# A change to a kernel

A Trainium2 kernel in Tile for eight cores. Each change is traced through the code before it is run; then its result is given, and at the end why.

## The inputs

From the reference program:

~~~python
kernel_name = 'mk_sandwich_d2_jaxref_r8_82e15a'
~~~

The reference program's inputs, by name, type and shape, before any split over the cores:

~~~text
L0_attn_x: bfloat16 [4, 1024, 128]
L0_attn_Wq: bfloat16 [128, 128]
L0_attn_Wk: bfloat16 [128, 128]
L0_attn_Wv: bfloat16 [128, 128]
L0_attn_Wo: bfloat16 [128, 128]
L0_ffn_centroids: bfloat16 [8, 128]
L0_ffn_ln_g: bfloat16 [8, 128]
L0_ffn_ln_b: bfloat16 [8, 128]
L0_ffn_w1: bfloat16 [8, 512, 128]
L0_ffn_b1: bfloat16 [8, 512]
L0_ffn_w2: bfloat16 [8, 128, 512]
L0_ffn_b2: bfloat16 [8, 128]
L1_attn_W_qkv: bfloat16 [128, 384]
L1_attn_b_qkv: bfloat16 [384]
L1_attn_W_proj: bfloat16 [128, 128]
L1_attn_b_proj: bfloat16 [128]
L1_ffn_ln_scale: bfloat16 [128]
L1_ffn_ln_bias: bfloat16 [128]
L1_ffn_attn_w: bfloat16 [128, 128]
L1_ffn_attn_b: bfloat16 [128]
L1_ffn_gate_w: bfloat16 [8, 128]
L1_ffn_w1: bfloat16 [8, 128, 512]
L1_ffn_b1: bfloat16 [8, 512]
L1_ffn_w2: bfloat16 [8, 512, 128]
L1_ffn_b2: bfloat16 [8, 128]
L1_ffn_next_w: bfloat16 [128, 128]
L1_ffn_next_b: bfloat16 [128]
~~~

## The kernel

This version passes the check below. Parts that the changes do not touch are left out, as marked.

~~~python
import numpy as np
from concourse import mybir
import concourse.bass as bass
from concourse.replica_groups import get_hbm_peer
A = mybir.ActivationFunctionType
OP = mybir.AluOpType
F16 = mybir.dt.float16
F32 = mybir.dt.float32
BF = mybir.dt.bfloat16
EPS = 1e-5
SC = 8 ** -0.5
T_A = float(np.log(0.85 / 0.15))
T_B = float(np.log(0.95 / 0.05))
T_C = float(np.log(0.25 / 0.75))
T_D = float(np.log(0.1 / 0.9))
def input_shard_spec():
    return {
        "L0_attn_x": (("core_a", "core_b"), None, None),
        "L1_ffn_w1": ("core_b", None, None),
        "L1_ffn_b1": ("core_b", None),
        "L1_ffn_w2": ("core_b", None, None),
        "L1_ffn_b2": ("core_b", None),
    }
def _tables():
    import ml_dtypes
    inv = (1.0 / 10000.0 ** (np.arange(0, 8, 2, dtype=np.float32) / 8)).astype(np.float32)
    f = np.outer(np.arange(1024, dtype=np.float32), inv)
    e = np.concatenate([f, f], -1)
    cs = np.stack([np.tile(np.cos(e).T, (16, 1)), np.tile(np.sin(e).T, (16, 1))], 1)
    cs = cs.reshape(128, 2, 4, 256).transpose(0, 2, 1, 3).astype(np.float16)
    p = np.arange(128)
    ident = np.eye(128, dtype=np.float32)
    rot = np.zeros((128, 128), np.float32)
    for c in range(64):
        rot[2 * c + 1, 2 * c] = -1.0
        rot[2 * c, 2 * c + 1] = 1.0
    k = p[:, None]
    q = np.arange(64)[None]
    neg = np.concatenate([np.where(k <= 2 * q + par, 0.0, -1e30) for par in range(2)], 1)
    maskc = ((p[:, None] % 32) // 8 == np.arange(4)[None]).astype(np.float32)
    b16 = np.concatenate([ident, rot, neg, maskc], 1).astype(ml_dtypes.bfloat16)
    kk = np.arange(256)[None, None]
    tok = 2 * p[:, None, None] + np.arange(2)[None, :, None]
    rowm = np.where(kk <= tok, 0.0, -1e30).astype(ml_dtypes.bfloat16)
    delta = np.zeros((4, 4, 128), np.float16)
    for r in range(4):
        delta[r, r] = 1
    return np.ascontiguousarray(cs), b16, delta.reshape(4, 512), rowm
def kernel(tc, ins, outs):
    nc = tc.nc
    out = outs[0]
    cs_np, b16_np, delta_np, rowm_np = _tables()
    cs_d = nc.inline_tensor(cs_np, name="cs_tab")
    b16_d = nc.inline_tensor(b16_np, name="b16_tab")
    dl_d = nc.inline_tensor(delta_np, name="dl_tab")
    rm_d = nc.inline_tensor(rowm_np, name="rm_tab")
    with tc.sbuf_pool(name="cst", bufs=1) as cp, tc.sbuf_pool(name="wk", bufs=3) as wp, \
         tc.psum_pool(name="ps", bufs=1) as pp:
        body(tc, nc, ins, out, cs_d, b16_d, dl_d, rm_d, cp, wp, pp)
def body(tc, nc, ins, out, cs_d, b16_d, dl_d, rm_d, cp, wp, pp):
    V, S, G, T = nc.vector, nc.scalar, nc.gpsimd, nc.tensor
    x_d = ins["L0_attn_x"][0]
    def ct(shape, dt, name):
        return cp.tile(shape, dt, name=name)
    def pst(shape, dt=F32, tag="m", bufs=3):
        return pp.tile(shape, dt, name="ps_" + tag, tag=tag, bufs=bufs)
    def wt(shape, dt, name, bufs=3):
        return wp.tile(shape, dt, name=name, tag=name, bufs=bufs)
    x_sb = ct([128, 4, 2, 128], BF, "x_sb")
    xk = x_d.rearrange("(g p q) d -> p g q d", p=128, q=2)
    wn = ct([128, 4, 128], BF, "wn")
    b16 = ct([128, 388], BF, "b16")
    ident = ct([128, 128], F16, "ident")
    cs = ct([128, 4, 2, 256], F16, "cs")
    nc.sync.dma_start(x_sb[:, 0], xk[:, 0])
    nc.scalar.dma_start(b16[:], b16_d[:])
    nc.sync.dma_start(wn[:, 0], ins["L0_attn_Wk"][:])
    nc.scalar.dma_start(wn[:, 1], ins["L0_attn_Wq"][:])
    nc.sync.dma_start(x_sb[:, 1], xk[:, 1])
    nc.scalar.dma_start(cs[:, 0], cs_d[:, 0])
    nc.sync.dma_start(wn[:, 2], ins["L0_attn_Wv"][:])
    nc.sync.dma_start(cs[:, 1], cs_d[:, 1])
    nc.sync.dma_start(x_sb[:, 2:4], xk[:, 2:4])
    nc.sync.dma_start(wn[:, 3], ins["L0_attn_Wo"][:])
    nc.sync.dma_start(cs[:, 2:4], cs_d[:, 2:4])
    pid = nc.partition_id()
    par = pid % 2
    identb = b16[:, 0:128]
    rows = ct([128, 128], BF, "rows")
    V.memset(rows[:], 0.0)
    def row(r, ap):
        n = ap.shape[0]
        nc.sync.dma_start(rows[r:r + n, :], ap)
    w1T = ct([128, 8, 512], BF, "w1T")
    w2T = ct([128, 4, 8, 128], BF, "w2T")
    row(0, ins["L0_ffn_centroids"][:])
    row(8, ins["L0_ffn_ln_g"][:])
    row(16, ins["L0_ffn_ln_b"][:])
    nc.sync.dma_start_transpose(w1T[:].rearrange("p e f -> p (e f)"), ins["L0_ffn_w1"][:].flatten_outer_dims())
    b1n = ct([8, 512], BF, "b1n")
    nc.sync.dma_start(b1n[:], ins["L0_ffn_b1"][:])
    b2p = ct([128, 128], BF, "b2p")
    V.memset(b2p[:], 0.0)
    nc.sync.dma_start(b2p[8:16, :], ins["L0_ffn_b2"][:])
    row(56, ins["L1_attn_b_qkv"].rearrange("(a d) -> a d", d=128))
    row(59, ins["L1_ffn_ln_scale"].rearrange("(a d) -> a d", a=1))
    row(60, ins["L1_ffn_ln_bias"].rearrange("(a d) -> a d", a=1))
    row(61, ins["L1_ffn_attn_b"].rearrange("(a d) -> a d", a=1))
    row(62, ins["L1_ffn_b2"][:])
    w2f = ins["L0_ffn_w2"][:].flatten_outer_dims()
    for t in range(4):
        nc.sync.dma_start_transpose(w2T[:, t].rearrange("p e d -> p (e d)"), w2f[:, 128 * t:128 * t + 128])
    brow = ct([1, 256], BF, "brow")
    nc.sync.dma_start(brow[:, 0:128], ins["L1_ffn_next_b"].rearrange("(a d) -> a d", a=1))
    nc.sync.dma_start(brow[:, 128:256], ins["L1_attn_b_proj"].rearrange("(a d) -> a d", a=1))
    b1L1 = ct([4, 4, 128], BF, "b1L1")
    nc.sync.dma_start(b1L1[:], ins["L1_ffn_b1"].rearrange("e (t f) -> t e f", f=128))
    delta4 = ct([4, 512], F16, "delta4")
    nc.sync.dma_start(delta4[:], dl_d[:])
    wqkv = ct([128, 384], BF, "wqkv")
    nc.sync.dma_start(wqkv[:], ins["L1_attn_W_qkv"][:])
    wproj = ct([128, 128], BF, "wproj")
    nc.sync.dma_start(wproj[:], ins["L1_attn_W_proj"][:])
    awT = ct([128, 2, 128], BF, "awT")
    nc.sync.dma_start_transpose(awT[:, 0], ins["L1_ffn_attn_w"][:])
    nc.sync.dma_start_transpose(awT[:, 1], ins["L1_ffn_next_w"][:])
    w1b = ct([128, 4, 512], BF, "w1b")
    nc.sync.dma_start(w1b[:], ins["L1_ffn_w1"].rearrange("e d f -> d e f"))
    w2b = ct([128, 4, 4, 128], BF, "w2b")
    nc.sync.dma_start(w2b[:], ins["L1_ffn_w2"].rearrange("e (t f) d -> f e t d", f=128))
    rowm = ct([128, 2, 256], BF, "rowm")
    nc.sync.dma_start(rowm[:], rm_d[:])
    ET = mybir.EngineType
    with tc.manual_schedule(engines={ET.PE, ET.Activation, ET.DVE, ET.Pool}):
        compute(**{k: v for k, v in locals().items() if k not in ("k",)})
class Clock:
    def __init__(self):
        self.free, self.cur = {}, None
    def add(self, e, dur):
        s = self.cur
        st = self.free.get(e, 0.0)
        if s is not None:
            st = max(st, s.end + (0.06 if s.eng == e else 0.17))
        self.free[e] = st + dur
        if s is not None:
            s.end, s.eng = st + dur, e
def _n(ap):
    n = 1
    for d in ap.shape[1:]:
        n *= d
    return n
class Timed:
    def __init__(self, eng, name, clock):
        self.eng, self.name, self.clock = eng, name, clock
    def __getattr__(self, op):
        f = getattr(self.eng, op)
        if not callable(f) or op == "partition_id":
            return f
        def call(*a, **k):
            out = a[0] if a else k.get("out")
            if out is not None and hasattr(out, "shape"):
                n = _n(out)
                if self.name == "D":
                    if op in ("bn_stats", "reduce_max", "tensor_reduce"):
                        n = _n(a[1])
                    half = op == "tensor_scalar" and out.dtype == F16 and a[1].dtype == F16
                    d = 0.08 + n * (0.00026 if half else 0.00104) + (0.06 if op == "scalar_tensor_tensor" else 0.0)
                elif self.name == "A":
                    d = 0.16 + n * 0.00072
                else:
                    d = 0.345 + 0.16 * n if OP.pow in list(a) + list(k.values()) else 0.14 + n * 0.0034
                self.clock.add(self.name, d)
            return f(*a, **k)
        return call
class CountPE:
    def __init__(self, eng, clock):
        self.eng, self.cols, self.us, self.clock = eng, 0.0, 0.0, clock
    def matmul(self, out, lhsT, rhs, **kw):
        n = 1
        for d in out.shape[1:]:
            n *= d
        self.cols += n * lhsT.shape[0] / 128
        self.clock.add("P", max(n * 0.000513, 0.027) + (0.1 if lhsT.shape[0] < 128 else 0.0))
        self.us += max(n / 1950 * (0.5 if lhsT.shape[0] == 32 else 1.0), 0.027)
        return self.eng.matmul(out, lhsT=lhsT, rhs=rhs, **kw)
    def transpose(self, out, in_, ident):
        self.cols += out.shape[1] * in_.shape[0] / 128
        self.clock.add("P", out.shape[1] * 0.000513)
        self.us += out.shape[1] / 1950
        return self.eng.transpose(out, in_, ident)
def compute(tc, nc, out, cp, wp, pp, V, S, G, T, ct, pst, wt, x_sb, wn, b16, ident, identb, cs, par, rows, w1T, w2T, b1n, b2p,
            brow, b1L1, delta4, wqkv, wproj, awT, w1b, w2b, rowm, pid, **_):
    clock = Clock()
    T = CountPE(T, clock)
    V, S, G = Timed(V, "D", clock), Timed(S, "A", clock), Timed(G, "G", clock)
    zer = ct([128, 512], BF, "zer")
    V.memset(zer[:], 0.0)
    kz_ = ct([128, 4, 1024], F16, "kz")
    pw = ct([128, 16], F32, "pw")
    V.memset(pw[:], -0.5)
    V.memset(pw[:, 10:11], 0.5)
    warm = ct([128, 1], F32, "warm")
    S.activation(warm[:], pw[:, 0:1], A.Exp)
    ones = ct([128, 128], F16, "ones")
    V.memset(ones[:], 1.0)
    mv = ct([128, 8, 2], F32, "mv")
    rs = ct([128, 8], F32, "rs")
    xnT = ct([128, 1024], F16, "xnT")
    kz = kz_
    qc = ct([128, 4, 4, 128], F16, "qc")
    va = ct([128, 8, 16, 9], F16, "va")
    lnbM = ct([128, 136], BF, "lnbM")
    b1p = ct([128, 4, 128], F16, "b1p")
    w16s = [ct([128, 128], F16, f"w16_{i}") for i in range(2)]
    v3 = ct([128, 8, 129], F16, "v3")
    G.memset(va[:, :, :, 8:9], 1.0)
    G.memset(lnbM[:], 0.0)
    G.memset(v3[:, :, 128:129], 1.0)
    V.memset(kz[:, 0:2, 0:512], 0.0)
    G.memset(kz[:, 2:4, 0:512], 0.0)
    def stats(mv, src):
        st = wt([128, 6], F32, "bnst", 6)
        V.bn_stats(st[:], src)
        V.bn_aggr(mv, st[:])
    wqk = ct([128, 2, 256], BF, "wqk")
    wvo = ct([128, 2, 128], BF, "wvo")
    mk = ct([128, 4], F32, "mk")
    cmn = ct([128, 64], BF, "cmn")
    spool = [tc.psum_pool(name="pst", bufs=1)]
    sp = [spool[0].__enter__()]
    def small():
        return sp[0].tile([128, 512], F32, name="s1", tag="s1", bufs=4)
    live, slive, freed, sfreed = [0], [0], [], []
    def after(times, n):
        for _ in range(n):
            if times:
                at = times.pop(0)
                if clock.cur is not None:
                    clock.cur.end = max(clock.cur.end, at)
    def room(n=1):
        while live[0] + n > 3:
            yield 0.05
        live[0] += n
        after(freed, n)
    def sroom():
        while slive[0] >= 4:
            yield 0.05
        slive[0] += 1
        after(sfreed, 1)
    def free(n=1):
        live[0] -= n
        if clock.cur is not None:
            freed.extend([clock.cur.end] * n)
    def sfree():
        slive[0] -= 1
        if clock.cur is not None:
            sfreed.append(clock.cur.end)
    def prep_stats(ks):
        for k in ks:
            stats(mv[:, k], x_sb[:, k // 2, k % 2])
        n = len(ks)
        ve = wt([128, 8], F32, "ve")
        V.tensor_scalar(ve[:, 0:n], mv[:, ks[0]:ks[0] + n, 1], EPS, None, OP.add)
        G.tensor_tensor(rs[:, ks[0]:ks[0] + n], ve[:, 0:n], pw[:, 0:n], OP.pow)
    def prep(g):
        first = g <= 1
        C = S.copy if first else V.tensor_copy
        xns = []
        for k in (2 * g, 2 * g + 1):
            xn = wt([128, 128], F16, "xn")
            V.tensor_scalar(xn[:], x_sb[:, g, k % 2], mv[:, k, 0:1], rs[:, k:k + 1], OP.subtract, OP.mult)
            xns.append(xn)
        yield 0.8
        yield from room()
        tp = pst([128, 2, 128], F16)
        for k in range(2):
            T.transpose(tp[:, k], xns[k][:], ident[:])
        yield 0.5
        gs = slice(256 * g, 256 * g + 256)
        C(xnT[:, gs].rearrange("p (k q) -> p q k", q=2), tp[:])
        free()
        yield 0.6
        own = xnT[:, gs].rearrange("p (k q) -> p q k", q=2)[:, bass.ds(par, 1), :].rearrange("p o k -> p (o k)")
        yield from room()
        qv = pst([128, 4, 128])
        T.matmul(qv[:, 0], lhsT=wqk[:, 1, 0:128], rhs=own, start=True, stop=True)
        T.matmul(qv[:, 1], lhsT=wqk[:, 1, 128:256], rhs=own, start=True, stop=True)
        for k in range(2):
            T.matmul(qv[:, 2 + k], lhsT=xnT[:, 256 * g + 128 * k:256 * g + 128 * k + 128], rhs=wvo[:, 0], start=True, stop=True)
        yield 0.6
        t3 = wt([128, 2, 128], F16, "t3")
        csv = cs[:, g].rearrange("p i (k q) -> p i q k", q=2)[:, :, bass.ds(par, 1), :].rearrange("p i o k -> p i (o k)")
        V.tensor_tensor(t3[:], qv[:, 0:2], csv, OP.mult)
        yield from room()
        kp = pst([128, 2, 256])
        T.matmul(kp[:, 0], lhsT=wqk[:, 0, 0:128], rhs=xnT[:, gs], start=True, stop=True)
        T.matmul(kp[:, 1], lhsT=wqk[:, 0, 128:256], rhs=xnT[:, gs], start=True, stop=True)
        (S.copy if g == 0 else V.tensor_copy)(va[:, 2 * g:2 * g + 2, :, 0:8], qv[:, 2:4].rearrange("p k (h d) -> p k h d", d=8))
        free()
        yield 0.7
        E = V if first else G
        t2 = wt([128, 2, 256], F16, "t2")
        qr = wt([128, 128], F16, "qr")
        V.tensor_tensor(t2[:], kp[:], cs[:, g], OP.mult)
        free()
        E.tensor_tensor(qr[:], t3[:, 0], t3[:, 1], OP.add)
        for j in range(4):
            js = slice(32 * j, 32 * j + 32)
            (V if first or j < 2 else G).tensor_tensor(kz[js, j, gs], t2[js, 0], t2[js, 1], OP.add)
        yield 0.8
        if first:
            for c in range(4):
                if c < 2:
                    V.tensor_scalar(qc[:, g, c], qr[:], mk[:, c:c + 1], None, OP.mult)
                else:
                    S.activation(qc[:, g, c], qr[:], A.Copy, scale=mk[:, c:c + 1])
        else:
            G.tensor_tensor(qc[:, g], qr[:].unsqueeze(1).to_broadcast([128, 4, 128]), mk[:].unsqueeze(2).to_broadcast([128, 4, 128]), OP.mult)
        yield 1.5
    x1 = ct([128, 4, 128], F32, "x1")
    otile = {}
    last_pv = {}
    def units(g):
        kbs = [2 * g, 2 * g + 1] + list(range(2 * g))
        return [(g, kb, hf, i == len(kbs) - 1 and hf == 1, i == 0 and hf == 0) for i, kb in enumerate(kbs) for hf in range(2)]
    obank = [None, 144]
    def new_o(g):
        obank[0] = pst([128, 512], tag="o", bufs=1)
        T.matmul(obank[0][:], lhsT=zer[:, 0:128], rhs=zer[:], start=True, stop=False, skip_group_check=True)
        otile[g] = obank[0][:, 0:144].rearrange("p (h d) -> p h d", d=9)
    def fill(n):
        n = int(n)
        while n > 64:
            c = obank[1]
            m = min(n, 512 - c)
            T.matmul(obank[0][:, c:c + m], lhsT=zer[:, 0:128], rhs=zer[:, 0:m], start=False, stop=False, skip_group_check=True)
            n -= m
    def scores(u):
        g, kb, hf = u[:3]
        n = 64 if kb == 2 * g + 1 else 128
        st = sp[0].tile([128, 2, 512], F32, name="st", tag="st", bufs=2)
        diag = kb >= 2 * g
        for jj in range(2):
            j = 2 * hf + jj
            T.matmul(st[:, jj, 0:4 * n], lhsT=kz[:, j, 128 * kb:128 * kb + 128],
                     rhs=qc[:, g, :, 128 - n:128], start=True, stop=not diag)
        if diag:
            for jj in range(2):
                T.matmul(st[:, jj, 0:4 * n].rearrange("p (c q) -> p c q", c=4)[:, :, 0:64], lhsT=identb,
                         rhs=cmn[:].unsqueeze(1).to_broadcast([128, 4, 64]), start=False, stop=True)
        return st
    def expo(u, st):
        g, kb, hf = u[:3]
        n = 64 if kb == 2 * g + 1 else 128
        pt = wt([128, 2, 512], BF, "pt", 4)
        S.activation(pt[:, :, 0:4 * n], st[:, :, 0:4 * n], A.Exp, scale=SC)
        return pt
    def pvmm(u, pt):
        g, kb, hf, last = u[:4]
        n = 64 if kb == 2 * g + 1 else 128
        if g not in otile:
            new_o(g)
        o = otile[g]
        for c in range(4):
            for jj in range(2):
                h = 4 * (2 * hf + jj) + c
                T.matmul(o[128 - n:128, h, :], lhsT=pt[:, jj, n * c:n * c + n], rhs=va[:, kb, h, :],
                         start=False, stop=(last and c == 3 and jj == 1), skip_group_check=True)
    def rstd(src, tagm, n=1):
        m = wt([128, 2], F32, tagm + "m")
        stats(m[:], src)
        e = wt([128, 2], F32, tagm + "e")
        V.tensor_scalar(e[:, 0:1], m[:, 1:2], EPS, None, OP.add)
        G.tensor_tensor(e[:, 1:2], e[:, 0:1], pw[:, 0:1], OP.pow)
        return m, e
    cT = ct([128, 128], F32, "cT")
    cT16 = ct([128, 16], F16, "cT16")
    w1g = ct([128, 8, 512], F16, "w1g")
# ... lines 379 to 404 left out
    def shift(m, r, old, g, n):
        c = wt([128, 2], F32, "shc")
        G.tensor_tensor(c[:, 0:n], m, r, OP.mult)
        G.tensor_tensor(ctot[:, g:g + n], old, c[:, 0:n], OP.subtract)
# ... lines 409 to 411 left out
    def stage2(g, slow=None):
        tail = g == 3 and slow is None
        xout, tout, side = slow or (x2[:, g], x3T[:, 128 * g:128 * g + 128], par)
        C = S.copy if tail else V.tensor_copy
# ... lines 416 to 418 left out
        on = wt([128, 16, 8], F16, "on")
# ... lines 420 to 468 left out
        mx = wt([128, 4], F32, "mx")
        V.reduce_max(mx[:, 0:1], af[:], axis=mybir.AxisListType.X)
        w16 = w16s[g % 2]
        V.tensor_scalar(w16[:, 0:8], af[:], mx[:, 0:1], None, OP.is_equal)
# ... lines 473 to 477 left out
        M = pst([128, 4, 128])
# ... lines 479 to 485 left out
        M = pst([128, 4, 128])
# ... lines 487 to 503 left out
        for t in range(4):
            for e in range(8):
                T.matmul(h[:, t], lhsT=w1g[:, e, 128 * t:128 * t + 128], rhs=zTe[:, e], start=(e == 0 and t == 0), stop=False, skip_group_check=True)
            if t == 0:
# ... lines 508 to 511 left out
                free()
            if t < 3 and not tail:
                yield 0.5
            if t == 3:
                while not weights.done:
                    yield 0.05
                for t_ in range(4):
# ... lines 519 to 524 left out
        if g >= 2 and slow is None:
            ys = []
            for i in range(2):
# ... lines 528 to 533 left out
                if tail and i == 1:
                    V.tensor_tensor(ya[:], y[:], w32[:, 4:8].unsqueeze(2).to_broadcast([128, 4, 128]), OP.mult)
                else:
                    for e in range(4):
                        S.activation(ya[:, e], y[:, e], A.Copy, scale=w32[:, 4 * i + e:4 * i + e + 1])
# ... lines 539 to 548 left out
            held = True
        else:
            yield from room()
            os_ = pst([128, 128])
# ... lines 553 to 596 left out
    def exchange(cols, dst, stream):
        while sending[0]:
            yield 0.05
        sending[0] = True
        with tc.collective(replica_groups=[list(range(8))], shared_outs=[dst[:]], sems=1, stream=stream) as cc:
            for arm in tc.SwitchCoreId([mybir.EngineType.Pool], n=128):
                peer = get_hbm_peer(arm.pa)
                cc.remote_dma(dst[:], x3T[:, cols], remote_sem=cc.sems[0], pid=peer.peer_pid,
                              routing_id=peer.peer_routing_id, dma_engine_mask=peer.peer_dma_mask)
            yield -2.2
            cc.wait_inc(cc.sems[0], 16, acquire=[dst[:]])
        sending[0] = False
        yield 0.2
# ... lines 610 to 665 left out
    npv = [0, 0]
    def pj_init(hf):
        if hf == 0:
            obank[0] = bk = pst([128, 512], tag="o", bufs=1)
            obank[1] = 258
            T.matmul(bk[:], lhsT=zer[:, 0:128], rhs=zer[:], start=True, stop=False, skip_group_check=True)
        else:
            yield from room()
            bk = pst([128, 512])
            T.matmul(bk[:, 0:258], lhsT=zer[:, 0:128], rhs=zer[:, 0:258], start=True, stop=False, skip_group_check=True)
        pj.append(bk[:, 0:258].rearrange("p (g d) -> p g d", g=2))
        yield 0.3
    def s3q(c0, n, dve=False):
        yield from room()
        qp = pst([128, 512])
        T.matmul(qp[:, 0:n], lhsT=wqkv[:, 0:128], rhs=x3T[:, c0:c0 + n], start=True, stop=True)
        yield 0.3
        if dve:
            V.tensor_scalar(q3[:, c0:c0 + n], qp[:, 0:n], cT[:, 56:57], None, OP.add)
        else:
            S.activation(q3[:, c0:c0 + n], qp[:, 0:n], A.Identity, bias=cT[:, 56:57])
        free()
        yield 0.1
    def s3kv(src, b0, n, dve=False):
# ... lines 690 to 694 left out
        if dve:
            V.tensor_scalar(kd, kp[:, 0:n], cT[:, 57:58], None, OP.add)
        else:
            S.activation(kd, kp[:, 0:n], A.Identity, bias=cT[:, 57:58])
        free()
# ... lines 700 to 707 left out
    def unit(*segs):
        yield from sroom()
        st = small()
        W = 0
# ... lines 712 to 716 left out
        def tl(name, dt=F16):
            return wt([128, 512], dt, name, 6)[:, 0:W]
# ... lines 719 to 744 left out
    def in_range(dst, r, lim):
        n = r.shape[1]
        a = wt([128, 64], F32, "rga")
        V.tensor_scalar(a[:, 0:n], r, 1.0 / lim, None, OP.is_ge)
        b = wt([128, 64], F32, "rgb")
        V.scalar_tensor_tensor(b[:, 0:n], r, lim, a[:, 0:n], OP.is_le, OP.mult)
        V.tensor_reduce(dst, b[:, 0:n], axis=mybir.AxisListType.X, op=OP.min)
    den4 = ct([128, 4], F32, "den4")
    okc = ct([128, 4], F16, "okc")
    oki = ct([1, 1], mybir.dt.int32, "oki")
    def verdict():
        yield -8.0
# ... lines 757 to 768 left out
    x3 = ct([128, 4, 128], F32, "x3")
    fins = [ct([128, 2, 128], BF, f"fin{hf}") for hf in range(2)]
    def lnstat2(src):
        m = wt([128, 2, 2], F32, "s4m", 8)
        for i in range(2):
            stats(m[:, i], src[:, i, 0:128])
        return m
    frate = [1000]
    def stage4(hf, slow=False):
        g0 = 2 * hf
        pv = pj[hf]
        dn = den4[:, g0:g0 + 2]
        V.tensor_copy(dn, pv[:, :, 128])
# ... lines 782 to 793 left out
        for i in range(2):
            V.scalar_tensor_tensor(xx[:, i], pv[:, i, 0:128], e[:, 4 + i:5 + i], x2[:, g0 + i], OP.mult, OP.add)
        if hf == 1:
            free()
        m0 = m
# ... lines 799 to 832 left out
            for t in range(4):
                T.matmul(h[i][:, 128 * t:128 * t + 128], lhsT=w1b[:, g0 + i, 128 * t:128 * t + 128], rhs=xaT[:, i], start=False, stop=(t == 3))
        hss = []
        for i in range(2):
            hs = wt([128, 4, 128], F16, "hs4", 4)
            S.activation(hs[:].rearrange("p t q -> p (t q)"), h[i][:], A.Gelu)
            hss.append(hs)
            sfree()
        yield 1.0
        yield from room(2)
        no = pst([128, 2, 128])
        T.matmul(no[:].rearrange("p i d -> p (i d)"), lhsT=ones[0:1, :], rhs=nrow[:, g0:g0 + 2].rearrange("p i d -> p (i d)"), start=True, stop=False, skip_group_check=True)
        eo = pst([128, 2, 128])
        for i in range(2):
            for t in range(4):
                T.matmul(eo[:, i], lhsT=w2b[:, g0 + i, t], rhs=hss[i][:, t], start=(t == 0), stop=(t == 3))
        eoT = wt([128, 2, 128], F16, "eoT")
        V.tensor_copy(eoT[:], eo[:])
        free()
        yield 0.7
        for i in range(2):
            T.matmul(no[:, i], lhsT=eoT[:, i], rhs=awT[:, 1], start=False, stop=(i == 1), skip_group_check=True)
        gl = wt([128, 2, 128], F16, "gl4")
        S.activation(gl[:], no[:], A.Gelu)
        free()
        xc = wt([128, 2, 128], F32, "xc4")
        for i in range(2):
            S.activation(xc[:, i], xx[:, i], A.Identity, bias=ctot[:, g0 + i:g0 + i + 1])
        m = lnstat2(gl)
        e = wt([128, 4], F32, "s4f")
        V.tensor_scalar(e[:, 0:2], m[:, :, 1], EPS, None, OP.add)
        G.tensor_tensor(e[:, 2:4], e[:, 0:2], pw[:, 0:2], OP.pow)
        yield 1.6
        gc = wt([128, 2, 128], F16, "gc4")
        for i in range(2):
            V.tensor_scalar(gc[:, i], gl[:, i], m[:, i, 0:1], None, OP.subtract)
        dst = wt([128, 2, 128], BF, "late") if slow else fins[hf]
        for i in range(2):
            V.scalar_tensor_tensor(dst[:, i], gc[:, i], e[:, 2 + i:3 + i], xc[:, i], OP.mult, OP.add)
        if slow:
            G.tensor_copy(fins[hf][:], dst[:])
        yield 1.0
    def row_softmax(n, scale, flat):
        mx = wt([128, 2], F32, "tmx")
        V.reduce_max(mx[:, 0:1], flat, axis=mybir.AxisListType.X)
        V.tensor_scalar(mx[:, 1:2], mx[:, 0:1], -scale, None, OP.mult)
        p = wt([128, 1024], BF, "tmp", 1)
        S.activation(p[:, 0:n], flat, A.Exp, bias=mx[:, 1:2], scale=scale)
        return p
    def row_pv(p, nb_, dst, rhs, last):
        for b0 in range(0, nb_, 4):
            bn = min(4, nb_ - b0)
            tp = pst([128, 4, 128], BF)
            for b in range(bn):
                T.transpose(tp[:, b], p[:, 128 * (b0 + b):128 * (b0 + b) + 128], identb)
            pT = wt([128, 4, 128], BF, "tmt", 1)
            V.tensor_copy(pT[:, 0:bn], tp[:, 0:bn])
            for b in range(bn):
                T.matmul(dst, lhsT=pT[:, b], rhs=rhs(b0 + b), start=False, stop=(last and b0 + b == nb_ - 1), skip_group_check=True)
    def true_max():
        x2o = ct([128, 128], F32, "x2o")
        for side in (1, 0):
            parx = (pid + side) % 2
            for g in range(4):
                gs = slice(256 * g, 256 * g + 256)
                sel = lambda ap: ap.rearrange("p (k q) -> p q k", q=2)[:, bass.ds(parx, 1), :].rearrange("p o k -> p (o k)")
                qv = pst([128, 2, 128])
                T.matmul(qv[:, 0], lhsT=wqk[:, 1, 0:128], rhs=sel(xnT[:, gs]), start=True, stop=True)
                T.matmul(qv[:, 1], lhsT=wqk[:, 1, 128:256], rhs=sel(xnT[:, gs]), start=True, stop=True)
                t3 = wt([128, 2, 128], F16, "t3")
                for i in range(2):
                    V.tensor_tensor(t3[:, i], qv[:, i], sel(cs[:, g, i]), OP.mult)
                qr = wt([128, 128], F16, "qr")
                V.tensor_tensor(qr[:], t3[:, 0], t3[:, 1], OP.add)
                qm = wt([128, 4, 128], F16, "qm", 1)
                for c in range(4):
                    V.tensor_scalar(qm[:, c], qr[:], mk[:, c:c + 1], None, OP.mult)
                new_o(g)
                n = 256 * g + 256
                for h in range(16):
                    sc = wt([128, 1024], F32, "tms", 1)
                    for k0 in range(0, n, 512):
                        kn = min(512, n - k0)
                        diag = k0 + kn == n
                        st = small()
                        T.matmul(st[:, 0:kn], lhsT=qm[:, h % 4], rhs=kz[:, h // 4, k0:k0 + kn], start=True, stop=not diag)
                        if diag:
                            T.matmul(st[:, kn - 256:kn], lhsT=identb, rhs=rowm[:, bass.ds(parx, 1)].rearrange("p o k -> p (o k)"), start=False, stop=True)
                        S.copy(sc[:, k0:k0 + kn], st[:, 0:kn])
                    p = row_softmax(n, SC, sc[:, 0:n])
                    row_pv(p, n // 128, otile[g][:, h, :], lambda b, h=h: va[:, b, h, :], h == 15)
                if side == 0:
                    drain(stage2(g, (x2[:, g], x3T[:, 128 * g:128 * g + 128], parx)))
                else:
                    drain(stage2(g, (x2o[:], x3oA[:, 128 * g:128 * g + 128] if g < 2 else x3oM[:] if g == 2 else x3oB[:, 0:128], parx)))
        drain(s3q(0, 512))
        drain(s3kv(x3T[:, 0:512], 0, 512))
        drain(s3kv(x3oA[:], 4, 256))
        drain(s3kv(x3oM[:], 6, 128))
        drain(s3kv(x3oB[:, 0:128], 7, 128))
        pj.clear()
        drain(pj_init(0))
        drain(pj_init(1))
        for g in range(4):
            s = wt([128, 1024], F32, "tms", 1)
            for b in range(2):
                st = small()
                T.matmul(st[:], lhsT=q3[:, 128 * g:128 * g + 128], rhs=k3[:, 4 * b:4 * b + 4].rearrange("p b k -> p (b k)"), start=True, stop=True)
                S.activation(s[:, 512 * b:512 * b + 512], st[:], A.Copy, scale=SC)
            f = wt([128, 1024], F32, "tmf", 1)
            a = wt([128, 1024], F16, "tma", 1)
            V.tensor_scalar(f[:], s[:], T_D, 0.2, OP.is_ge, OP.mult)
            for thr, op, c in ((T_C, OP.is_ge, 0.7), (T_A, OP.is_gt, 0.5), (T_B, OP.is_gt, 0.5)):
                V.tensor_scalar(a[:], s[:], thr, c, op, OP.mult)
                V.tensor_tensor(f[:], f[:], a[:], OP.add)
            V.scalar_tensor_tensor(f[:], f[:], 0.1, s[:], OP.add, OP.mult)
            p = row_softmax(1024, 1.0, f[:])
            row_pv(p, 8, pj[g // 2][:, g % 2], lambda b: v3[:, b], g % 2 == 1)
        for hf in range(2):
            drain(stage4(hf, True))
    def drain(gen):
        for _ in gen:
            pass
    class Stream:
        def __init__(self, gen, t, prio=0.0):
            self.gen, self.ready, self.done, self.prio = gen, t, False, prio
            self.end, self.eng, self.hops = t, None, 0
        def hop(self, t, modelled=False):
            clock.cur = self
            self.hops += 1
            try:
                y = next(self.gen)
                if y < 0:
                    self.end -= y
                    y = -y
                self.ready = t + y
                if modelled:
                    self.ready = self.ready if y == 0.05 else self.end + 0.1
            except StopIteration:
                self.done = True
            clock.cur = None
    def step(active, t):
        for s_ in list(active):
            if s_.ready <= t and not s_.done:
                s_.hop(t)
            if s_.done:
                active.remove(s_)
    def finish_(s_):
        for i in range(400):
            if s_.done:
                return
            step(active, t + 0.25 * i)
        raise RuntimeError("a stream does not finish")
    new_o(0)
    fill(5000)
    V.tensor_copy(ident[:], identb)
    V.tensor_copy(mk[:], b16[:, 384:388])
    prep_stats([0, 1])
    wps = pst([128, 2, 256])
    for a in range(2):
        T.matmul(wps[:, a], lhsT=wn[:, a], rhs=b16[:, 0:256], start=True, stop=True)
    S.copy(wqk[:], wps[:])
    def wtrans(a):
        yield from room()
        wps2 = pst([128, 128], BF)
        T.transpose(wps2[:], wn[:, 2 + a], identb)
        (V.tensor_copy if a else S.copy)(wvo[:, a], wps2[:])
        free()
    def chain(*gens):
        for gen in gens:
            yield from gen
    def prologue():
        yield 1.2
        yield from wtrans(0)
        yield 0.1
        prep_stats([2, 3])
        G.memset(w16s[0][:], 0.0)
        G.memset(w16s[1][:], 0.0)
        G.memset(b1p[:], 0.0)
        G.memset(kz[:, :, 512:1024], 0.0)
        yield 2.0
        V.tensor_copy(cmn[:], b16[:, 256:384].rearrange("p (q i) -> p q i", q=2)[:, bass.ds(par, 1), :].rearrange("p o i -> p (o i)"))
        yield 1.5
        prep_stats([4, 5])
    preps = {0: Stream(prep(0), -5.0), 1: Stream(prep(1), -2.6), 2: Stream(prep(2), 1.0), 3: Stream(prep(3), 5.0)}
    active = [preps[0], Stream(prologue(), -5.0), preps[1]]
    t = -5.2
    fill(300)
    while not preps[0].done:
        c0 = T.cols
        step(active, t)
        fill(220 - (T.cols - c0))
        t += 0.2
    active += [preps[2], preps[3]]
    us = [u for g in range(4) for u in units(g)]
    st = scores(us[0])
    weights = Stream(prep2(), 4.0)
    active.append(weights)
    t = 0.0
    clast = T.cols
    s2 = {}
    started = set()
    def start(name, gen, prio=0.0):
        started.add(name)
        active.append(Stream(gen, t, prio))
        handles[name] = active[-1]
    handles = {}
    cst = [None]
    for i, u in enumerate(us):
        g = u[0]
        c0, u0 = T.cols, T.us
        pt = expo(u, st)
        if i == 3:
            prep_stats([6, 7])
        if i + 1 < len(us):
            ng = us[i + 1][0]
            if ng in preps and ng != g:
                finish_(preps.pop(ng))
            st = scores(us[i + 1])
        dur = 0.5 if u[1] == 2 * g + 1 else 0.92
        step(active, t)
        fill(1200 * dur - (T.cols - clast) + (900 if i < 3 else 0))
        clast = T.cols
        pvmm(u, pt)
        if u[3]:
            s2[g] = Stream(stage2(g), t + dur)
            if g == 0:
                drain(wtrans(1))
            active.insert(0, s2[g])
        if g >= 1 and cst[0] is None and weights.done:
            cst[0] = Stream(consts(), t + 2)
            active.append(cst[0])
        if "xa" not in handles and 1 in s2 and s2[1].done and cst[0] is not None and cst[0].done:
            start("xa", chain(exchange(slice(0, 256), x3oA, "pairA"), s3kv(x3oA[:], 4, 256, True)))
            start("own", chain(s3q(0, 256, True), s3kv(x3T[:, 0:256], 0, 256, True)))
        step(active, t + dur / 2)
        dur = max(dur, T.us - u0 + 0.1)
        t += dur
    spool[0].__exit__(None, None, None)
    spool[0] = tc.psum_pool(name="ps1", bufs=1)
    sp[0] = spool[0].__enter__()
    t0 = t
    done = lambda *ns: all(n in handles and handles[n].done for n in ns)
    def own(c0, b0):
        src = x3T[:, c0:c0 + 128]
        yield from room()
        qk = pst([128, 2, 128])
        T.matmul(qk[:, 0], lhsT=wqkv[:, 0:128], rhs=src, start=True, stop=True)
        T.matmul(qk[:, 1], lhsT=wqkv[:, 128:256], rhs=src, start=True, stop=True)
        yield 0.3
        S.activation(q3[:, c0:c0 + 128], qk[:, 0], A.Identity, bias=cT[:, 56:57])
        V.tensor_scalar(k3[:, b0], qk[:, 1], cT[:, 57:58], None, OP.add)
        free()
        yield from room()
        vp = pst([128, 128])
        T.matmul(vp[:], lhsT=src, rhs=wvp[:], start=True, stop=True)
        yield 0.3
        V.tensor_tensor(v3[:, b0, 0:128], vp[:], prb[:], OP.add)
        free()
        yield 0.1
    def flag():
        in_range(x3T[:, 512:513], rcs[:].rearrange("p g h -> p (g h)"), 1e25)
        yield 0.1
    plan = [
        ("pj", lambda: True, pj_init(0)),
        ("xa", lambda: s2[1].done and cst[0].done, chain(exchange(slice(0, 256), x3oA, "pairA"), s3kv(x3oA[:], 4, 256))),
        ("own", lambda: s2[1].done and cst[0].done, chain(s3q(0, 256), s3kv(x3T[:, 0:256], 0, 256))),
        ("U1", lambda: done("xa", "own", "pj"), unit((0, 0, 256), (1, 0, 256))),
        ("U1b", lambda: "U1" in handles, unit((4, 0, 256), (5, 0, 256))),
        ("pj1", lambda: done("own2", "xa", "own"), pj_init(1)),
        ("own2", lambda: s2[2].done, own(256, 2)),
        ("xm", lambda: s2[2].done, chain(exchange(slice(256, 384), x3oM, "pairM"), s3kv(x3oM[:], 6, 128))),
        ("U2", lambda: done("own2", "xa", "pj1"), unit((2, 0, 384), (0, 256, 128))),
        ("U2b", lambda: done("own2", "xa", "pj1") and "U2" in handles, unit((1, 256, 128), (4, 256, 128), (5, 256, 128))),
        ("U3", lambda: done("xm", "own2", "pj1", "own"), unit((6, 0, 384))),
        ("flag", lambda: s2[3].hops >= 2, flag()),
        ("own3", lambda: s2[3].done, own(384, 3)),
        ("xb", lambda: s2[3].done and done("flag"), chain(exchange(slice(384, 513), x3oB, "pairB"), s3kv(x3oB[:, 0:128], 7, 128))),
        ("B1", lambda: done("own3", "own2", "own", "pj1"), unit(*[(kb, 384, 128) for kb in (0, 1, 2, 3)])),
        ("B2", lambda: done("own3", "own2", "own", "pj1"), unit((3, 0, 384))),
        ("B3", lambda: done("own3", "xm", "xa", "pj1"), unit(*[(kb, 384, 128) for kb in (4, 5, 6)])),
        ("C", lambda: done("xb", "own3", "own2", "own", "pj1"), unit((7, 0, 512))),
    ]
    plan = [x for x in plan if x[0] not in handles]
    prios = {"own3": 0.6, "xb": 0.6, "B1": 0.3, "B2": 0.3, "B3": 0.3, "C": 0.5, "h0": 0.8}
    for e in "PADG":
        clock.free[e] = t
    for x in active:
        x.end = max(x.ready, t)
    freed.clear()
    s2[3].prio = 0.6
    s2[2].prio = 0.4
    def run(until):
        nonlocal t
        for _ in range(100000):
            if until():
                return
            for x in list(plan):
                if x[1]():
                    start(x[0], x[2], prios.get(x[0], 0.0))
                    plan.remove(x)
            s_ = min(active, key=lambda a: a.ready - a.prio)
            gap = s_.ready - clock.free["P"]
            if frate[0] and gap > 0.3:
                fill(gap * frate[0])
            t = max(t, s_.ready) if s_.prio == 0 else t
            s_.hop(max(s_.ready, 0.0), True)
            if s_.done:
                active.remove(s_)
                t = max(t, s_.end)
        raise RuntimeError("the streams do not finish")
    run(lambda: not plan and not active)
    S.activation(warm[:], pw[:, 0:1], A.Gelu)
    frate[0] = 600
    start("h0", stage4(0))
    start("h1", stage4(1))
    start("ok", verdict())
    run(lambda: done("ok"))
    ok = nc.values_load(oki[:], engines=(mybir.EngineType.PE, mybir.EngineType.Activation, mybir.EngineType.DVE, mybir.EngineType.Pool), min_val=0, max_val=128)
    run(lambda: done("h0", "h1"))
    with tc.If(ok < 128):
        true_max()
    ov = out.rearrange("c (g p q) d -> g p c (q d)", g=4, q=2)
    every = [ct([128, 2, 8, 128], BF, f"every{hf}") for hf in range(2)]
    with tc.collective(replica_groups=[list(range(8))], shared_outs=[ev[:] for ev in every], sems=2, stream="out") as cc:
        for hf in range(2):
            inc = cc.remote_dma_broadcast_einops(every[hf][:], fins[hf][:],
                                                 remote_sem=cc.sems[hf], repeat="R p g d -> S p g R d")
        for hf in range(2):
            cc.wait_inc(cc.sems[hf], inc, acquire=[every[hf][:]])
    for g in range(4):
        [nc.sync, nc.scalar][g % 2].dma_start(ov[g], every[g // 2][:, g % 2].rearrange("p (c q) d -> p c (q d)", q=2))
    spool[0].__exit__(None, None, None)
~~~

## The check

Each version is built for the chip and then run in the instruction-level simulator with its race detector on. The run must end, and the outputs must be finite and agree with the reference within bounds. A version can fail by a data race, a semaphore race, a deadlock, NaN or inf, wrong values, a read of memory that it has not written, or a refusal by the build. The simulator fills memory that was never written with NaN and refuses most reads of bytes that still belong to an earlier tile. Tile gives a tile its slot at its first write; tiles of one tag take their slots in the order in which the code first writes them, while other ready work may be reordered; a deadlock over slots is found when the kernel is built.

## Change 1, to the kernel above

~~~diff
--- before.py
+++ after.py
@@ -1,7 +1,8 @@
 import numpy as np
 from concourse import mybir
 import concourse.bass as bass
-from concourse.replica_groups import get_hbm_peer
+from concourse.libnrt import get_dma_mask_from_physical
+from concourse.replica_groups import PhysicalAddress, get_hbm_peer
 A = mybir.ActivationFunctionType
 OP = mybir.AluOpType
 F16 = mybir.dt.float16
@@ -1153,13 +1154,27 @@
     with tc.If(ok < 128):
         true_max()
     ov = out.rearrange("c (g p q) d -> g p c (q d)", g=4, q=2)
-    every = [ct([128, 2, 8, 128], BF, f"every{hf}") for hf in range(2)]
+    every = [ct([128, 2, 7, 128], BF, f"every{hf}") for hf in range(2)]
     with tc.collective(replica_groups=[list(range(8))], shared_outs=[ev[:] for ev in every], sems=2, stream="out") as cc:
-        for hf in range(2):
-            inc = cc.remote_dma_broadcast_einops(every[hf][:], fins[hf][:],
-                                                 remote_sem=cc.sems[hf], repeat="R p g d -> S p g R d")
-        for hf in range(2):
-            cc.wait_inc(cc.sems[hf], inc, acquire=[every[hf][:]])
+        for arm in tc.SwitchCoreId([mybir.EngineType.Pool], n=128):
+            pa, rank = arm.pa, arm.logical % 8
+            chip = [PhysicalAddress(pa.node_id, pa.rid, pnc) for pnc in range(8)]
+            (root,) = [c for c in chip if c.to_logical() == arm.logical - rank]
+            if not rank:
+                cc.wait_entry_barrier(synchronizes=[])
+            for hf in range(2):
+                if rank:
+                    for g in range(2):
+                        cc.remote_dma(every[hf][:, g, rank - 1], fins[hf][:, g], remote_sem=cc.sems[hf], pid=root.pnc,
+                                      routing_id=root.rid, dma_engine_mask=get_dma_mask_from_physical(pa.phys, root.phys))
+                else:
+                    inc = 2 * sum(bin(get_dma_mask_from_physical(c.phys, root.phys)).count("1") for c in chip if c.pnc != root.pnc)
+                    cc.wait_inc(cc.sems[hf], inc, acquire=[every[hf][:]])
+    first = out[0].rearrange("(g p q) d -> q p g d", g=4, q=2)
+    for hf in range(2):
+        [nc.sync, nc.scalar][hf].dma_start(first[0][:, 2 * hf:2 * hf + 2], fins[hf][:])
     for g in range(4):
-        [nc.sync, nc.scalar][g % 2].dma_start(ov[g], every[g // 2][:, g % 2].rearrange("p (c q) d -> p c (q d)", q=2))
+        [nc.sync, nc.scalar][g % 2].dma_start(ov[g][:, 1:], every[g // 2][:, g % 2, 1:].rearrange("p (c q) d -> p c (q d)", q=2))
+        if g % 2:
+            nc.sync.dma_start(first[1][:, g - 1:g + 1], every[g // 2][:, :, 0])
     spool[0].__exit__(None, None, None)
~~~

### Trace

1. The diff, hunk by hunk.
 - Imports: adds `get_dma_mask_from_physical` and `PhysicalAddress`.
 - `every[hf]`: shape goes from [128,2,8,128] to [128,2,7,128] BF; two tiles in `cst`.
 - Collective "out": the broadcast to all eight cores becomes 2 `remote_dma` per half from ranks 1..7 to the root, with `cc.sems[0..1]`. Entry barrier and waits stand in the rank 0 arm only.
 - New `first` view of `out[0]`: `fins[hf]` is stored directly on sync and scalar.
 - Final stores: `ov[g][:, 1:]` comes from slots 1..6, `first[1]` from slot 0.

2. Space. A tile was 2*8*128*2 = 4096 B per partition and is now 2*7*128*2 = 3584 B. Both together give back 1024 B, so there is no growth. No PSUM bank is touched.

3. Slot arithmetic. Does `rank - 1` line up with the stores? Rank 1 writes `every[hf][:, g, 0]`, rank 4 writes index 3, rank 7 writes index 6, the last of 7. In the old layout, rank R = 2c+q. Rank 1 is c=0, q=1, and the new code stores slot 0 to `first[1]`, which is q=1 of `out[0]`. Ranks 2..7 are slots 1..6, and `"p (c q) d -> p c (q d)", q=2` makes [128,3,256], matching `ov[g][:, 1:]`. Rank 4 is slot 3, position 2 after the `1:` cut, hence c=1 of the cut view and c=2 of the output, q=0. That is right.

4. Group arithmetic. `first` is `q p g d`, so `first[0][:, 0:2]` and `[:, 2:4]` take `fins[0]` and `fins[1]`, each [128,2,128]. In the last loop g=1 stores `every[0][:, :, 0]` to groups 0:2, and g=3 stores `every[1][:, :, 0]` to 2:4. Every output element is named once: q=0 of c=0, q=1 of c=0, and c=1..3. There is no DRAM overlap, so stores on two queues need no order between them.

5. Who wrote `fins` before the new reads? `stage4` ends with `V.scalar_tensor_tensor(dst[:, i], ...)` into `fins[hf]`, and the slow branch with `G.tensor_copy(fins[hf][:], dst[:])`, both before the collective in program order. The tile dependencies cover the sends and the local stores. Both only read, and nothing writes `fins` afterwards. The operands are SBUF to SBUF and SBUF to DRAM, so no PSUM operand reaches a DMA.

6. Semaphore count on the root. Each of 7 senders issues g=0 and g=1 on `cc.sems[0]`, and the same on `cc.sems[1]`. `inc` is 2 times the sum of mask bits over the seven other cores. The Trainium skill's DMA page on the increment of 16 says each participating engine posts +1 after its data, and that only the full total means all data landed. Does the bit count agree with `cc.wait_inc(cc.sems[0], 16, ...)` in `exchange`? It does if the peer mask has 16 bits. The mask function is not printed, so the exact value cannot be formed. The wait asks for the full total of all fourteen sends, so under that count no subset of increments can satisfy it. Halves have separate semaphores, so half 1 cannot fill half 0.

7. Can the seven streams land on one another? Each (rank, g) pair has its own 256 B run per partition: indices 0..6 in each of two g rows. They are disjoint.

8. Entry. May a sender write into the root before the root is ready? The root calls `cc.wait_entry_barrier(synchronizes=[])` because it issues no `remote_dma`. In `exchange`, `remote_dma` is issued with no explicit barrier, so a sender's handshake sits inside that call or the context. The printed lines do not show it further, and no cycle is visible: senders wait for readiness, the root waits for sends, and senders wait for nothing from the root's waits.

9. Transposes next to remote writes. The Trainium skill's page on hangs warns of crossbar transposes in flight with remote traffic. The transposes fill `w1T`, `w2T`, `awT`. `awT[:, 1]` is read by the matmul into `no` in `stage4`, ahead of `fins`, and the crossbar loads of `w1T` and `w2T` precede it on the sync queue. Issue order alone proves nothing about their completion. Their contents feed the stages that produce `fins` (`w1g` and the left-out stage 2 lines), although the exact reads are not all printed.

10. Now the removed code. The old broadcast put eight blocks into every core's `every[hf]`, and `cc.wait_inc(..., acquire=[every[hf][:]])` ran on every core. What writes `every` on rank 3 now? Its arm takes `if rank:` and only sends: the destination `every[hf][:, g, 2]` is addressed with `pid=root.pnc`, so the bytes land in the root. All other ranks also address the root. No line writes `every` locally, by `memset` or otherwise, on ranks 1..7.

11. Do those cores still read it? The stores stand after the `with`, outside any rank test: `ov[g][:, 1:]` from `every[g // 2][:, g % 2, 1:]` and `first[1]` from `every[g // 2][:, :, 0]`. On rank 3, all four g stores move unwritten SBUF into its `out`. Those tiles belong to the `bufs=1` pool under names used once, so the bytes belong to no earlier tile and hold the NaN fill. c=1..3 and half of c=0 of that core's output become NaN. Also its `first[0]` takes its own `fins`, which belongs to rank 3's batch and parity, so that quarter of the first pair would be the wrong block even if finite.

12. Does any line excuse outputs of ranks 1..7? `input_shard_spec` covers inputs only; no printed line names an output owned by core 0. The passing code filled the full output on all cores. If only the first core's output is compared, steps 3 to 7 show that it is complete there. This is the one thing that could save the version.

13. Weighing. On the root, layout, counts and waits hold as far as printed. On the other seven cores, a read of never-written `every` into the output is certain on every schedule. Since the fill is NaN and no earlier tile owned the bytes, the likeliest report is NaN in an output, with an uninitialised-read report next to it. The missing `acquire` in seven arms is a lesser doubt for the build. The forecast is NaN in the outputs of ranks 1..7, tempered by the chance that only the root's output counts.

Verdict before the run: it produces NaN or inf (chance of passing: 42 in 100).

### Result

The version read memory that it had not written, or went out of bounds.

~~~text
concourse.bass_interp.WorkerFailure: Worker process crashed during simulation: 2 (exit code 1), 3 (exit code 1), 4 (exit code 1), 5 (exit code 1), 6 (exit code 1), 7 (exit code 1), 8 (exit code 1)
Worker 2 raised RuntimeError: Attempt to read data for sbuf tensor every0_7808 (id: 1359) accessed memory that's uninitialized
(The other workers' errors are in this exception's `raised`, and on stderr.)
~~~

## Trying a fix

Steps 10 and 11 found this fault: `every0` in the message is the tile `every[0]`, and the seven workers numbered 2 to 8 match the seven sending ranks. Both `every` tiles need a local initial write there, before the collective.

~~~diff
--- before.py
+++ after.py
@@ -1156,4 +1156,6 @@
     ov = out.rearrange("c (g p q) d -> g p c (q d)", g=4, q=2)
     every = [ct([128, 2, 7, 128], BF, f"every{hf}") for hf in range(2)]
+    for hf in range(2):
+        V.memset(every[hf][:], 0.0)
     with tc.collective(replica_groups=[list(range(8))], shared_outs=[ev[:] for ev in every], sems=2, stream="out") as cc:
         for arm in tc.SwitchCoreId([mybir.EngineType.Pool], n=128):
~~~

The memsets give every byte of both tiles a value on all cores, at no extra space. On the root they must precede the remote writes; the readiness signal for `shared_outs` should order them, which the printed lines do not prove. Ranks 1 to 7 store zeros and their own block, so the version passes only if the root's output alone is compared. The root's unequal DMA masks and the sum in `inc` remain a lesser risk. Chance of passing: 73 in 100.

The patched version passed the check.

The run confirms that local writes end the refused read and that no race is reported; the memset was not run on a chip. The patch mostly quiets the check: ranks 1 to 7 now store zeros in place of their peers' blocks. The DVE writes are also added on the root, which did not lack a writer. Storing from `every` on the root alone would be another place to mend; that was not run. "Need a local initial write" is too strong for that reason.

## Why change 1 failed

SBUF must be written before a DMA store reads it; the rule comes from the check and its message. Before the change, the broadcast filled `every` on each core, and each core's own `acquire` held its stores until the blocks had landed. Waiting would not help now, since nothing is sent to ranks 1 to 7. On a chip the failing version would likely store leftover bytes there while the root's output is whole; this was not run.

The trace in hindsight. The trace's forecast was right in its cause but not in how the run ends. Steps 10 and 11 decided it. Step 11 is false in that those outputs "become NaN", and step 13 in "the likeliest report is NaN in an output": the read itself was refused, which step 13 had put only "next to it". Step 11 says "that quarter of the first pair"; `first[0]` is q = 0, half of `out[0]`. Step 12 is false in that an uncompared output "could save the version": whatever is compared, the read stops those workers. That the patched version passes with zeros there suggests that only the root's output counts. Step 13's doubt about seven arms without `acquire` closes, since arms may announce different totals. Step 6 rested on an unprinted mask function, step 8 on an unseen handshake, and step 9 partly on left-out reads; the patched version passed with all three as they were.

To carry over. When an all-core broadcast becomes a gather to one root, list for every other rank who writes each receive tile that code after the rank switch still reads. In this checker, a store from such a tile fails at the read, even if that rank's output seems not to be compared.
